# A change to a kernel

A Trainium2 kernel in raw Bass for eight cores. Each change is traced through the code before it is run; then its result is given, and at the end why.

## The inputs

From the reference program:

~~~python
kernel_name = 'mk_seq_postln_d1_jaxref_2048_a02b2d'
def setup_inputs(seed: int = 0):
    np.random.seed(seed)
    _w = jnp.asarray
    def _L0_attn_setup():
        import jax, jax.numpy as jnp
        import numpy as np
        B, S, D, H = (4, 2048, 2048, 16)
        DH = D // H
        key = jax.random.key(seed)
        ks = jax.random.split(key, 11)
        p = 0.02
        return {'x': jax.random.normal(ks[0], (B, S, D), jnp.float32), 'Wq': jax.random.normal(ks[1], (D, D), jnp.float32) * p, 'bq': jax.random.normal(ks[2], (D,), jnp.float32) * p, 'Wk': jax.random.normal(ks[3], (D, D), jnp.float32) * p, 'bk': jax.random.normal(ks[4], (D,), jnp.float32) * p, 'Wv': jax.random.normal(ks[5], (D, D), jnp.float32) * p, 'bv': jax.random.normal(ks[6], (D,), jnp.float32) * p, 'Wo': jax.random.normal(ks[7], (D, D), jnp.float32) * p, 'bo': jax.random.normal(ks[8], (D,), jnp.float32) * p, 'spiral_weight': jax.random.normal(ks[9], (H,), jnp.float32), 'helix_rotation': jax.random.normal(ks[10], (D,), jnp.float32)}
    _L0_attn_in = _L0_attn_setup()
    def _L0_ffn_setup():
        import jax, jax.numpy as jnp
        import numpy as np
        L, N, E, H, K = (2048, 8, 2048, 8192, 8)
        key = jax.random.key(seed)
        ks = jax.random.split(key, 6)
        return {'x': jax.random.normal(ks[0], (L, N, E), dtype=jnp.float32), 'proj1': jax.random.normal(ks[1], (H, E), dtype=jnp.float32) * 0.02, 'proj1_bias': jax.random.normal(ks[2], (H,), dtype=jnp.float32) * 0.02, 'proj2': jax.random.normal(ks[3], (E, H), dtype=jnp.float32) * 0.02, 'proj2_bias': jax.random.normal(ks[4], (E,), dtype=jnp.float32) * 0.02, 'gate_w': jax.random.normal(ks[5], (E, K), dtype=jnp.float32)}
    _L0_ffn_in = _L0_ffn_setup()
    _d = {
        "L0_attn_x": _L0_attn_in["x"],
        "L0_attn_Wq": _L0_attn_in["Wq"],
        "L0_attn_bq": _L0_attn_in["bq"],
        "L0_attn_Wk": _L0_attn_in["Wk"],
        "L0_attn_bk": _L0_attn_in["bk"],
        "L0_attn_Wv": _L0_attn_in["Wv"],
        "L0_attn_bv": _L0_attn_in["bv"],
        "L0_attn_Wo": _L0_attn_in["Wo"],
        "L0_attn_bo": _L0_attn_in["bo"],
        "L0_attn_spiral_weight": _L0_attn_in["spiral_weight"],
        "L0_attn_helix_rotation": _L0_attn_in["helix_rotation"],
        "L0_ffn_proj1": _L0_ffn_in["proj1"],
        "L0_ffn_proj1_bias": _L0_ffn_in["proj1_bias"],
        "L0_ffn_proj2": _L0_ffn_in["proj2"],
        "L0_ffn_proj2_bias": _L0_ffn_in["proj2_bias"],
        "L0_ffn_gate_w": _L0_ffn_in["gate_w"],
    }
    _x0 = _d["L0_attn_x"]
    _d["L0_attn_x"] = jax.random.normal(jax.random.fold_in(jax.random.key(seed), 1), (4, 2048, 2048), dtype=_x0.dtype)
    del _x0
    return _d
~~~

## The kernel

This version passes the check below. Parts that the changes do not touch are left out, as marked.

~~~python
import contextlib
import math
import numpy as np
import concourse.bass as bass
import concourse.mybir as mybir
from concourse.bass_utils import run_bass_kernel_spmd
F32 = mybir.dt.float32
BF16 = mybir.dt.bfloat16
AF = mybir.ActivationFunctionType
ALU = mybir.AluOpType
AX = mybir.AxisListType
PI = math.pi
RSQRT_DH = 1.0 / math.sqrt(128.0)
EPS = 1e-5
NRING = 6
G_P2 = 64
def ring(n):
    return n if n < 2 else (n - 2) % NRING
def ring_full(n):
    return 16 if n < 2 else 16 * ((n - 2) // NRING + 1)
V_SEQ = ([(0, b) for b in range(8)] + [(1, b) for b in range(8)]
         + [(0, b) for b in range(8, 16)] + [(1, b) for b in range(8, 16)]
         + [(c, b) for c in (2, 3) for b in range(16)])
V_POS = {cb: n for n, cb in enumerate(V_SEQ)}
V_JOBS = [4, 3, 3, 2, 3, 3, 3, 3, 4, 4, 4, 4, 4, 0, 0, 0]
def jobs(h):
    return 6 + V_JOBS[h] if h < 13 else 7 if h == 13 else 5 if h == 14 else 0
def job(h, j):
    if h == 13 and j == 6:
        return "k", 15, 0
    if h == 14:
        return ("k", 15, j + 1) if j < 3 else ("q", 15, j - 3)
    if j < 4:
        return "k", h + 1, j
    if j < 6:
        return "q", h + 1, j - 4
    return ("v",) + V_SEQ[20 + sum(V_JOBS[:h]) + j - 6]
def job_ends(h, j):
    if h < 13:
        return (16 * j + 15) // jobs(h)
    return (16 * j + 15) // 8 if j < 6 else 15
def begun(h, tc):
    n = jobs(h) * tc if h < 13 else 8 * tc if h == 14 or tc < 12 else 48 + 4 * tc
    return min(n, 16 * jobs(h))
JOBS = [(h, j) for h in range(16) for j in range(jobs(h))]
JOB_BANK = {job(h, j): 6 + n % 2 for n, (h, j) in enumerate(JOBS)}
def norm_step(h):
    return 13 if h in (3, 13) else 12
def turn(h, tc):
    return 18 * h - (h > 0) + tc + (h > 0 and tc > 2) + (h < 15 and tc > norm_step(h))
def build():
    nc = bass.Bass("TRN2", target_bir_lowering=False)
    xtc = nc.dram_tensor("xtc", [16, 128, 2048], F32, kind="ExternalInput").ap()
    xn = nc.dram_tensor("xn", [1024, 2048], F32, kind="ExternalInput").ap()
    wqt = nc.dram_tensor("wqt", [16, 128, 2048], F32, kind="ExternalInput").ap()
    wkt = nc.dram_tensor("wkt", [16, 128, 2048], F32, kind="ExternalInput").ap()
    wvc = nc.dram_tensor("wvc", [16, 128, 2048], F32, kind="ExternalInput").ap()
    won = nc.dram_tensor("won", [16, 128, 2048], F32, kind="ExternalInput").ap()
    p1t = nc.dram_tensor("p1t", [64, 128, 2048], F32, kind="ExternalInput").ap()
    p2n = nc.dram_tensor("p2n", [4, 16, 128, 2048], F32, kind="ExternalInput").ap()
    bvr = nc.dram_tensor("bvr", [1, 2048], F32, kind="ExternalInput").ap()
    bor = nc.dram_tensor("bor", [1, 2048], F32, kind="ExternalInput").ap()
    b2r = nc.dram_tensor("b2r", [1, 2048], F32, kind="ExternalInput").ap()
    b1b = nc.dram_tensor("b1b", [128, 64], F32, kind="ExternalInput").ap()
    consts = nc.dram_tensor("consts", [128, 68], F32, kind="ExternalInput").ap()
    xbo_scr = nc.dram_tensor("xbo_scr", [1024, 2048], F32, kind="Internal").ap()
    x1_scr = nc.dram_tensor("x1_scr", [1024, 2048], F32, kind="Internal").ap()
    r2_scr = nc.dram_tensor("r2_scr", [1024, 512], F32, kind="Internal").ap()
    out = nc.dram_tensor("out", [1024, 2048], F32, kind="ExternalOutput").ap()
    with contextlib.ExitStack() as ctx:
        def sbuf(name, shape, dt, **kw):
            return ctx.enter_context(nc.sbuf_tensor(name, shape, dt, **kw))
        def sem(name):
            return ctx.enter_context(nc.semaphore(name))
        H = sbuf("H", [128, 65536], BF16, is_transpose_dest=True)
        X = sbuf("X", [128, 16384], BF16, is_transpose_dest=True)
        W = sbuf("W", [128, NRING * 2048], BF16)
        wslab = [W[:, i * 2048:(i + 1) * 2048] for i in range(NRING)]
        b2_bc = sbuf("b2_bc", [128, 2048], F32)
        bo_bc = sbuf("bo_bc", [128, 2048], F32)
        ln_st = [sbuf(f"ln_st{i}", [128, 24 if i < 7 else 30], F32) for i in range(8)]
        ln_mv = [sbuf(f"ln_mv{i}", [128, 2], F32) for i in range(8)]
        ln_cols = sbuf("ln_cols", [128, 24], F32)
        ln_sd, ln_rs, ln_nm = [[ln_cols[:, k * 8 + i:k * 8 + i + 1] for i in range(8)]
                               for k in range(3)]
        eps_sb = sbuf("eps_sb", [128, 1], F32)
        pool_a = [H[:, 49152 + i * 1024:49152 + (i + 1) * 1024] for i in range(16)]
        kbuf2 = [X[:, i * 2048:(i + 1) * 2048] for i in range(2)]
        qbuf = [X[:, 4096 + i * 1024:5120 + i * 1024] for i in range(2)]
        pbuf = [X[:, 6144 + i * 1024:7168 + i * 1024] for i in range(3)]
        acc = X[:, 9216:11264].bitcast(F32)
        rec = X[:, 11264:13312].bitcast(F32)
        avraw = X[:, 13312:15360].bitcast(F32)
        rec15 = H[:, 28672:30720].bitcast(F32)
        avraw15 = H[:, 30720:32768].bitcast(F32)
        sq_q = X[:, 15360:16384]
        wk = [wslab[0], H[:, 63488:65536]]
        wv1 = [H[:, 55296 + i * 2048:57344 + i * 2048] for i in range(4)]
        part = [X[:, i * 1024:(i + 1) * 1024].bitcast(F32) for i in range(16)]
        hl = b2_bc[:, 0:1024].bitcast(BF16)
        bv_bc = [b2_bc[:, 1024 + i * 512:1536 + i * 512] for i in range(2)]
        wo_sb = ([H[:, 32768 + i * 2048:32768 + (i + 1) * 2048] for i in range(4)]
                 + wslab[2:6] + [H[:, 16384 + i * 2048:18432 + i * 2048] for i in range(6)]
                 + [H[:, 12288 + i * 2048:14336 + i * 2048] for i in range(2)])
        xb = [H[:, i * 4096:(i + 1) * 4096].bitcast(F32) for i in range(3)]
        x1bf = [H[:, 40960 + i * 2048:40960 + (i + 1) * 2048] for i in range(2)]
        p1_own = [H[:, 45056 + i * 2048:47104 + i * 2048] for i in range(2)]
        hid = [H[:, i * 1024:(i + 1) * 1024] for i in range(64)]
        x1ld = [bo_bc[:, i * 512:(i + 1) * 512] for i in range(4)]
# ... lines 110 to 122 left out
        cw_sb = sbuf("cw_sb", [128, 16], F32)
        sinv = sbuf("sinv", [128, 16], F32)
        cosv = sbuf("cosv", [128, 16], F32)
        qsc = sbuf("qsc", [128, 16], F32)
        bqs = sbuf("bqs", [128, 16], F32)
        bks = sbuf("bks", [128, 16], F32)
        b1_sb = sbuf("b1_sb", [128, 64], F32)
        ones_sq_sb = sbuf("ones_sq_sb", [128, 128], BF16)
        onesf_sb = sbuf("onesf_sb", [128, 128], F32)
        xpieces = sbuf("xpieces", [128, 1024], F32)
        xpiece = [xpieces[:, i * 512:(i + 1) * 512] for i in range(2)]
        kbuf = [kbuf2[i % 2] for i in range(15)] + [xpieces[:].bitcast(BF16)]
        nmax = sbuf("nmax", [128, 2], F32)
        nsel = sbuf("nsel", [128, 8], F32)
        nbc = sbuf("nbc", [128, 2], F32)
        nprod = sbuf("nprod", [128, 1], F32)
        nroot = sbuf("nroot", [128, 1], F32)
        half_sb = sbuf("half_sb", [128, 1], F32)
        warm = sbuf("warm", [128, 1], F32)
        neg_b = sbuf("neg_b", [128, 16], F32)
        ps = ctx.enter_context(nc.psum_tensor("ps", [128, 4096], F32))
        bank = [ps[:, i * 512:(i + 1) * 512] for i in range(8)]
        pair = [ps[:, 0:1024], ps[:, 1024:2048]]
        ps_av = ps[:, 2048:3072]
        s_bias, s_late = sem("s_bias"), sem("s_late")
        s_bo = sem("s_bo")
        s_bv = [sem("s_bv0"), sem("s_bv1")]
        s_b2 = sem("s_b2")
        s_xt = [sem(f"s_xt{i}") for i in range(8)]
        s_x = [sem(f"s_x{i}") for i in range(16)]
        s_xp = [sem("s_xp0"), sem("s_xp1")]
        s_xbo = [sem("s_xbo0"), sem("s_xbo1")]
        s_wk = [sem("s_wk0"), sem("s_wk1")]
        s_wq = sem("s_wq")
        s_wv = [sem(f"s_wv{i}") for i in range(4)]
        s_wv1 = [sem(f"s_wv1{i}") for i in range(4)]
        s_w = [sem(f"s_w{i}") for i in range(NRING)]
        s_own = [sem("s_own0"), sem("s_own1")]
        s_wo = [sem(f"s_wo{i}") for i in range(16)]
        s_wl = [sem(f"s_wl{i}") for i in range(4)]
        s_xb = [sem(f"s_xb{i}") for i in range(3)]
        s_x1w = [sem(f"s_x1w{i}") for i in range(3)]
        s_x1r = [sem(f"s_x1r{i}") for i in range(4)]
        s_r2w = sem("s_r2w")
        s_r2r = sem("s_r2r")
        s_out = sem("s_out")
        pe_k, pe_q, pe_v = sem("pe_k"), sem("pe_q"), sem("pe_v")
        pe_part, d_part = sem("pe_part"), sem("d_part")
        pe_nsum, pe_nall = sem("pe_nsum"), sem("pe_nall")
        pe_sc, pe_av, pe_den = sem("pe_sc"), sem("pe_av"), sem("pe_den")
        pe_wo = sem("pe_wo")
        pe_f1, pe_p2, pe_f2 = sem("pe_f1"), sem("pe_p2"), sem("pe_f2")
        pe_last = sem("pe_last")
        a_trig, a_k, a_q = sem("a_trig"), sem("a_k"), sem("a_q")
        a_ksq, a_qsq, a_exp = sem("a_ksq"), sem("a_qsq"), sem("a_exp")
        a_av, a_den = sem("a_av"), sem("a_den")
        a_sd1, a_x1 = sem("a_sd1"), sem("a_x1")
        a_gelu, a_sd2 = sem("a_gelu"), sem("a_sd2")
        a_out = sem("a_out")
        d_trig, d_const, d_v = sem("d_trig"), sem("d_const"), sem("d_v")
        d_nsel, d_nprod = sem("d_nsel"), sem("d_nprod")
        d_acc, d_hl, d_norm = sem("d_acc"), sem("d_hl"), sem("d_norm")
        d_xbo, d_r1 = sem("d_xbo"), sem("d_r1")
        d_mv1, d_x1bf = sem("d_mv1"), sem("d_x1bf")
        d_r2, d_mv2, d_nm2 = sem("d_r2"), sem("d_mv2"), sem("d_nm2")
        d_out = sem("d_out")
        g_root, g_negb = sem("g_root"), sem("g_negb")
        g_out = sem("g_out")
        def x_t(c, i):
            return H[:, c * 8192 + i * 512:c * 8192 + (i + 1) * 512]
        def v_blk(c, b):
            o = 32768 + (c % 2) * 8192 + b * 512
            return H[:, o:o + 512]
        def half(i, n=1024):
            return slice(i * n, (i + 1) * n)
        block = ctx.enter_context(nc.Block())
        @block.sync
        def _(e):
            e.dma_start(out=consts_sb[:], in_=consts[:]).then_inc(s_bias, 16)
            def load_bv(c):
                e.dma_start(out=bv_bc[c % 2],
                            in_=bvr[:, half(c, 512)].to_broadcast([128, 512]),
                            ).then_inc(s_bv[c % 2], 16)
            load_bv(0)
            load_bv(1)
            e.wait_ge(d_v, 18)
            e.dma_start(out=b1_sb[:], in_=b1b[:]).then_inc(s_late, 16)
            e.dma_start(out=bo_bc[:], in_=bor.to_broadcast([128, 2048]),
                        ).then_inc(s_bo, 16)
            for i in range(33):
                if i == 5:
# ... lines 214 to 236 left out
            e.wait_ge(d_v, 64)
            e.wait_ge(pe_den, 16)
            e.dma_start(out=b2_bc[:], in_=b2r.to_broadcast([128, 2048])).then_inc(s_b2, 16)
            x1t = X[:].rearrange("p (i c) -> p i c", c=1024)
            for s in range(8):
# ... lines 242 to 254 left out
            def x1_load(n):
                p, s = divmod(n, 8)
                e.dma_start(out=x1ld[n % 4],
                            in_=x1_scr[s * 128:(s + 1) * 128, half(p, 512)],
                            ).then_inc(s_x1r[n % 4], 16)
# ... lines 260 to 271 left out
                            ).then_inc(s_r2r, 16)
            for s in range(8):
                rows = slice(s * 128, (s + 1) * 128)
                if s < 4:
                    e.wait_ge(d_r2, 25 + s)
                    x1_load(28 + s)
                e.wait_ge(d_out, 2 * s + 1)
                e.dma_start(out=out[rows, 1536:2048], in_=r2[3][s]).then_inc(s_out, 16)
                e.wait_ge(g_out, s + 1)
                e.dma_start(out=out[rows, 1024:1536], in_=r2[2][s]).then_inc(s_out, 16)
                e.wait_ge(d_out, 2 * s + 2)
                e.dma_start(out=out[rows, 512:1024], in_=r2[1][s]).then_inc(s_out, 16)
            e.wait_ge(s_out, 512)
        @block.gpsimd
        def _(e):
            def load(dst, src, done):
                e.dma_start(out=dst, in_=src, max_dma_last_dim=8192).then_inc(done, 16)
            for g in range(4):
                load(H[:, half(g, 2048)], xtc[g], s_x[g])
                load(wslab[2 + g], wvc[g], s_wv[g])
                load(H[:, half(4 + g, 2048)], xtc[4 + g], s_x[4 + g])
                load(wv1[g], wvc[4 + g], s_wv1[g])
            load(wk[0], wkt[0], s_wk[0])
            load(wslab[1], wqt[0], s_wq)
            for i in range(8, 16):
                load(H[:, half(i, 2048)], xtc[i], s_x[i])
            load(wk[1], wkt[1], s_wk[1])
            for h in range(16):
                if h < 15:
                    if h < 14:
                        e.wait_ge(pe_k, 4 * (h + 1))
                        load(wk[h % 2], wkt[h + 2], s_wk[h % 2])
                    e.wait_ge(pe_q, 2 * (h + 1))
                    load(wslab[1], wqt[h + 1], s_wq)
                e.wait_ge(d_nprod, h + 1)
                e.tensor_tensor(nroot[:], nprod[:], half_sb[:], ALU.pow).then_inc(g_root, 1)
                e.wait_ge(g_root, h + 1)
                e.tensor_single_scalar(neg_b[:, h:h + 1], nroot[:], -1.0,
                                       ALU.mult).then_inc(g_negb, 1)
                if h == 1:
                    e.wait_ge(pe_v, 24)
                    for g in range(4):
                        load(wslab[2 + g], wvc[8 + g], s_wv[g])
                if h == 9:
                    e.wait_ge(pe_v, 48)
                    for g in range(4):
                        load(wslab[2 + g], wvc[12 + g], s_wv[g])
                if h == 12:
                    e.wait_ge(pe_av, 192)
                    for d in range(4):
                        load(wo_sb[d], won[d], s_wo[d])
                if h == 13:
                    e.wait_ge(pe_v, 64)
                    for d in range(4, 8):
                        load(wo_sb[d], won[d], s_wo[d])
                if h == 14:
                    e.wait_ge(pe_k, 64)
# ... lines 329 to 331 left out
            for d in range(14, 16):
                load(wo_sb[d], won[d], s_wo[d])
            def slab(n, src):
                load(wslab[ring(n)], src, s_w[ring(n)])
            for n in range(2):
                slab(n, p1t[n])
# ... lines 338 to 363 left out
        def _(t):
            def k_mm(h, c, i, b):
                return t.matmul(bank[b], wk[h % 2][:, half(i, 128)], x_t(c, i),
                                start=(i == 0), stop=(i == 15))
            def q_mm(c, i, b):
                return t.matmul(bank[b], wslab[1][:, half(i, 128)], x_t(c, i),
                                start=(i == 0), stop=(i == 15))
            def v_mm(c, blk, i, b, i0=0, i1=16):
                w = wv1[i // 4] if c == 1 else wslab[2 + i // 4]
                return t.matmul(bank[b], x_t(blk // 4, i)[:, half(blk % 4, 128)],
                                w[:, half(i % 4, 512)],
                                start=(i == i0), stop=(i == i1 - 1))
            def norm_sums(h, dst):
                t.wait_ge(a_ksq, 2 * (h + 1))
                t.wait_ge(a_qsq, 2 * (h + 1))
                for c in range(4):
                    t.matmul(dst[32 * c:32 * c + 32, 0:512], ones_sq_sb[:, 0:32],
                             hl[:, half(c, 512)], start=True, stop=True)
                for c in range(4):
                    ins = t.matmul(dst[32 * c:32 * c + 32, 512:768],
                                   ones_sq_sb[:, 0:32], sq_q[:, half(c, 256)],
                                   start=True, stop=True)
                ins.then_inc(pe_nsum, 1)
            def norm_all(h, dst):
                t.wait_ge(d_nsel, h + 1)
                t.matmul(dst[:, 0:8], onesf_sb[:], nsel[:], start=True,
                         stop=True).then_inc(pe_nall, 1)
            for g in range(4):
# ... lines 392 to 407 left out
            def k_job(c, b):
                for i in range(16):
                    if i % 4 == 0:
                        t.wait_ge(s_x[4 * c + i // 4], 16)
                    ins = k_mm(0, c, i, b)
                ins.then_inc(pe_k, 1)
            def q_job(c, b):
                for i in range(16):
                    ins = q_mm(c, i, b)
                ins.then_inc(pe_q, 1)
            def v_job(blk, b, i0=0, i1=16):
                for i in range(i0, i1):
                    ins = v_mm(0, blk, i, b)
                if i1 == 16:
                    ins.then_inc(pe_v, 1)
# ... lines 423 to 446 left out
            def filler(h, u):
                j, i = divmod(u, 16)
                kind, hd, c = job(h, j)
                b = JOB_BANK[job(h, j)]
                if i == 0:
# ... lines 452 to 454 left out
                    else:
# ... lines 456 to 460 left out
                        else:
                            t.wait_ge(d_v, V_POS[hd2, c2] + 1)
                if kind == "k":
                    if c == 0 and i == 0:
                        t.wait_ge(s_wk[hd % 2], 16 * (hd // 2 + 1))
                    ins = k_mm(hd, c, i, b)
                    if i == 15:
                        ins.then_inc(pe_k, 1)
                elif kind == "q":
                    if c == 0 and i == 0:
                        t.wait_ge(s_wq, 16 * (hd + 1))
                    ins = q_mm(c, i, b)
                    if i == 15:
                        ins.then_inc(pe_q, 1)
                else:
                    if hd >= 2 and c == 0 and i % 4 == 0:
                        t.wait_ge(s_wv[i // 4], 16 * hd)
                    ins = v_mm(hd, c, i, b)
                    if i == 15:
                        ins.then_inc(pe_v, 1)
            def fill(h, u0, u1):
                for u in range(u0, u1):
                    filler(h, u)
            def p_v(n):
                h, tc = divmod(n, 16)
                t.wait_ge(a_exp, n + 1)
                if tc == 0 and h > 0:
                    t.wait_ge(a_av, h)
                if h % 4 == 0 and tc in (0, 12, 13, 14, 15):
                    t.wait_ge(d_v, V_POS[h // 4, max(11, tc)] + 1)
                for sc in range(2):
                    ins = t.matmul(bank[4 + sc], v_blk(h // 4, tc)[:, half(h % 4, 128)],
                                   pbuf[n % 3][:, half(sc, 512)],
                                   start=(tc == 0), stop=(tc == 15))
                ins.then_inc(pe_av, 1)
            def denom(h, dst):
                t.wait_ge(d_hl, h + 1)
                for sc in range(2):
                    for part in range(2):
                        ins = t.matmul(dst[:, half(sc, 512)], ones_sq_sb[:],
                                       hl[:, half(2 * part + sc, 512)],
                                       start=(part == 0), stop=(part == 1))
                ins.then_inc(pe_den, 1)
            def wo_ready(d):
                t.wait_ge(s_wo[d], 16)
                t.wait_ge(d_norm, d + 1)
            def wo_mm(s, d, c):
                ins = t.matmul(bank[s * 4 + c], pool_a[d][:, half(s, 128)],
                               wo_sb[d][:, half(c, 512)], start=(d == 0), stop=(d == 15))
                if d == 15:
                    ins.then_inc(pe_wo, 1)
            def wo_fill(d):
                wo_ready(d)
                for c in (2, 3):
                    wo_mm(1, d, c)
            for h in range(16):
                t.wait_ge(a_k, 4 * (h + 1))
                t.wait_ge(a_q, 2 * (h + 1))
                for tc in range(16):
                    n = 16 * h + tc
                    k = turn(h, tc)
                    if n == 1:
                        t.wait_ge(d_nprod, 1)
                    elif tc == 3 and h > 0:
                        t.wait_ge(a_exp, n)
                    elif tc == 4 and h > 0:
                        t.wait_ge(a_den, h)
                    elif tc == norm_step(h) + 1 and h < 15:
                        t.wait_ge(a_exp, n)
# ... lines 530 to 579 left out
            for d in range(14):
                for c in (0, 1):
                    wo_mm(1, d, c)
                if d == 5:
                    t.wait_ge(a_exp, 256)
                    denom(15, pair[1])
            t.wait_ge(a_den, 16)
            for d in range(14):
                for c in (2, 3):
# ... lines 589 to 672 left out
        def _(a):
            a.wait_ge(d_trig, 1)
            a.activation(out=sinv[:], in_=w_sb[:], func=AF.Sin)
            a.drain()
            a.activation(out=cosv[:], in_=cw_sb[:], func=AF.Sin).then_inc(a_trig, 1)
            a.activation(out=warm[:], in_=eps_sb[:], func=AF.Exp)
            a.wait_ge(d_const, 1)
            def k_out(h, c):
                a.wait_ge(pe_k, 4 * h + c + 1)
                a.activation(out=kbuf[h][:, half(c, 512)], in_=k_from(h, c),
                             func=AF.Identity, scale=sinv[:, h:h + 1],
                             bias=bks[:, h:h + 1]).then_inc(a_k, 1)
            def q_out(h, c):
                a.wait_ge(pe_q, 2 * h + c + 1)
                a.activation(out=qbuf[h % 2][:, half(c, 512)], in_=q_from(h, c),
                             func=AF.Identity, scale=qsc[:, h:h + 1],
                             bias=bqs[:, h:h + 1]).then_inc(a_q, 1)
            def k_from(h, c):
                return bank[(0, 1, 6, 7)[c] if h == 0 else JOB_BANK["k", h, c]]
            def q_from(h, c):
                return bank[2 + c if h == 0 else JOB_BANK["q", h, c]]
            def k_square(h, i):
                a.wait_ge(a_k, 4 * h + 2 * i + 2)
                a.activation(out=hl[:, half(i)], in_=kbuf[h][:, half(i)],
                             func=AF.Square).then_inc(a_ksq, 1)
            def q_square(h, c0, c1):
                a.wait_ge(a_q, 2 * h + c1)
                a.activation(out=sq_q[:, c0 * 512:c1 * 512],
                             in_=qbuf[h % 2][:, c0 * 512:c1 * 512],
                             func=AF.Square).then_inc(a_qsq, c1 - c0)
            def p_v_out(h):
                a.wait_ge(pe_av, 16 * (h + 1))
                if 0 < h < 15:
                    a.wait_ge(d_norm, h)
                a.activation(out=avraw if h < 15 else avraw15, in_=ps_av, func=AF.Copy).then_inc(a_av, 1)
            def denom_out(h, src):
                a.wait_ge(pe_den, h + 1)
                a.activation(out=rec if h < 15 else rec15, in_=src, func=AF.Copy).then_inc(a_den, 1)
            a.wait_ge(d_v, 16)
            k_out(0, 0)
            k_out(0, 1)
            k_square(0, 0)
            q_out(0, 0)
            q_out(0, 1)
            q_square(0, 0, 2)
            k_out(0, 2)
            k_out(0, 3)
            k_square(0, 1)
            for h in range(16):
                for tc in range(16):
                    n = 16 * h + tc
                    if tc == 0:
                        a.wait_ge(g_negb, h + 1)
                    if n >= 3:
                        a.wait_ge(pe_av, n - 2)
                        a.wait_ge(d_acc, n - 2)
                    a.wait_ge(pe_sc, n + 1)
                    a.activation(out=pbuf[n % 3], in_=pair[turn(h, tc) % 2], func=AF.Exp,
                                 bias=neg_b[:, h:h + 1]).then_inc(a_exp, 1)
                    if tc == 0 and h > 0:
                        p_v_out(h - 1)
                    if tc == 2 and h > 0:
                        denom_out(h - 1, pair[(turn(h, 2) + 1) % 2])
                    for j in range(jobs(h)):
                        kind, hd, c = job(h, j)
                        if job_ends(h, j) == tc and kind == "k":
                            if (hd, c) == (15, 0):
                                a.wait_ge(s_xbo[0], 256)
                                a.wait_ge(s_xbo[1], 256)
                            k_out(hd, c)
                        if job_ends(h, j) == tc and kind == "q":
                            q_out(hd, c)
                    if h < 15:
# ... lines 746 to 757 left out
            for s in range(8):
                a.wait_ge(d_mv1, s + 1)
                a.activation(out=ln_sd[s][:], in_=ln_mv[s][:, 1:2], func=AF.Sqrt,
                             bias=eps_sb[:]).then_inc(a_sd1, 1)
                a.wait_ge(d_x1bf, s + 1)
                a.activation(out=xb[s % 3], in_=xb[s % 3], func=AF.Identity,
                             scale=ln_rs[s][:], bias=ln_nm[s][:]).then_inc(a_x1, 1)
            a.wait_ge(s_late, 16)
            for ho in range(64):
                a.wait_ge(pe_f1, ho + 1)
                if ho == 0:
                    a.wait_ge(s_x1w[0], 48)
                    a.wait_ge(s_x1w[1], 48)
                    a.wait_ge(s_x1w[2], 32)
                a.activation(out=hid[ho], in_=ps[:, half(ho % 4)], func=AF.Gelu,
                             bias=b1_sb[:, ho:ho + 1]).then_inc(a_gelu, 1)
            for s in range(8):
                a.wait_ge(d_mv2, s + 1)
                a.activation(out=ln_sd[s][:], in_=ln_mv[s][:, 1:2], func=AF.Sqrt,
                             bias=eps_sb[:]).then_inc(a_sd2, 1)
                a.wait_ge(d_nm2, s + 1)
                a.activation(out=r2[0][s], in_=r2[0][s], func=AF.Identity,
                             scale=ln_rs[s][:], bias=ln_nm[s][:]).then_inc(a_out, 1)
                a.wait_ge(a_out, s + 1)
# ... lines 782 to 784 left out
        def _(v):
            v.memset(eps_sb[:], EPS)
            v.memset(half_sb[:], 0.5)
            v.memset(ones_sq_sb[:], 1.0)
            v.memset(onesf_sb[:], 1.0)
            v.wait_ge(s_bias, 16)
# ... lines 791 to 812 left out
            def v_out(c, blk, b):
                v.wait_ge(pe_v, V_POS[c, blk] + 1)
                if c >= 2 and blk == 0:
                    v.wait_ge(s_bv[c % 2], 32)
                    v.wait_ge(pe_av, 64 * (c - 1))
                v.tensor_add(v_blk(c, blk), bank[b], bv_bc[c % 2]).then_inc(d_v, 1)
            def norm_pick(h, src):
                v.wait_ge(pe_nsum, h + 1)
                v.tensor_reduce(nmax[:, 0:1], src[:, 0:512], AX.X, ALU.max)
                v.tensor_reduce(nmax[:, 1:2], src[:, 512:768], AX.X, ALU.max)
                v.drain()
                v.tensor_scalar(nsel[:, 0:4], pick4_sb, nmax[:, 0:1], None, ALU.mult)
                v.tensor_scalar(nsel[:, 4:8], pick4_sb, nmax[:, 1:2], None,
                                ALU.mult).then_inc(d_nsel, 1)
            def norm_out(h, src):
                v.wait_ge(pe_nall, h + 1)
                v.tensor_reduce(nbc[:], src[:, 0:8].rearrange("p (n f) -> p n f", n=2),
                                AX.X, ALU.max)
                v.drain()
                if h > 0:
                    v.wait_ge(g_root, h)
                v.tensor_scalar(nprod[:], nbc[:, 0:1], nbc[:, 1:2], 1e-30, ALU.mult,
                                ALU.add).then_inc(d_nprod, 1)
            def recip(h, i):
                v.wait_ge(a_den, h + 1)
                r = rec if h < 15 else rec15
                v.reciprocal(r[:, half(i, 256)], r[:, half(i, 256)])
            def normalise(h):
                v.wait_ge(a_av, h + 1)
                v.drain()
                v.tensor_mul(pool_a[h], avraw if h < 15 else avraw15,
                             rec if h < 15 else rec15).then_inc(d_norm, 1)
            def add_bo(i):
                v.wait_ge(s_xp[i % 2], 16 * (i // 2 + 1))
                v.tensor_add(xpiece[i % 2], xpiece[i % 2],
                             bo_bc[:, half(i % 4, 512)]).then_inc(d_xbo, 1)
            for g in range(4):
                v.drain()
                for a in range(16):
                    c, blk = V_SEQ[a]
                    if g < 3:
                        v.wait_ge(pe_part, 16 * g + a + 1)
                    else:
                        v.wait_ge(pe_v, a + 1)
                    if g == 0 and a % 8 == 0:
                        v.wait_ge(s_bv[c], 16)
                    if g < 3:
                        v.tensor_add(part[a], bank[a % 8],
                                     bv_bc[c] if g == 0 else part[a]).then_inc(d_part, 1)
                    else:
                        v.tensor_add(v_blk(c, blk), bank[a % 8], part[a]).then_inc(d_v, 1)
            for blk in range(8, 12):
                v_out(0, blk, 4 + blk % 2)
                if blk == 10:
                    norm_pick(0, pair[1])
            norm_out(0, pair[1])
            for h in range(16):
                for tc in range(16):
                    n = 16 * h + tc
                    if tc == norm_step(h) and h < 15:
                        norm_pick(h + 1, pair[(turn(h, tc) + 1) % 2])
                    if tc == norm_step(h) + 1 and h < 15:
                        norm_out(h + 1, pair[(turn(h, tc - 1) + 1) % 2])
                    if tc == 1:
                        v.wait_ge(a_exp, n + 1)
                        v.drain()
                        v.tensor_add(acc, pbuf[(n - 1) % 3], pbuf[n % 3]).then_inc(d_acc, 2)
                    if tc > 1:
                        v.wait_ge(a_exp, n + 1)
                        v.drain()
                        v.tensor_add(acc, acc, pbuf[n % 3]).then_inc(d_acc, 1)
                    if 0 < h < 15 and 3 <= tc <= 6:
                        recip(h - 1, tc - 3)
                    if 0 < h < 15 and tc == 7:
                        normalise(h - 1)
                    if 0 < h < 12 and tc in (1, 8, 10) and (h, tc) != (11, 10):
                        if h == 1 and tc == 1:
                            v.wait_ge(s_bo, 16)
                        add_bo(3 * h - 3 + (1, 8, 10).index(tc))
                    for j in range(jobs(h)):
                        kind, c, blk = job(h, j)
                        if job_ends(h, j) == tc and kind == "v":
                            v_out(c, blk, JOB_BANK[kind, c, blk])
                    if tc == 15:
                        v.drain()
                        v.tensor_copy(hl[:, half(0)], acc)
                        v.drain()
                        v.tensor_sub(hl[:, half(1)], acc, hl[:, half(0)]).then_inc(d_hl, 1)
            for h in (14, 15):
                for i in range(4):
                    recip(h, i)
                normalise(h)
            for s in range(8):
                v.wait_ge(s_xb[s % 3], 16 * (s // 3 + 1))
                for c in range(4):
                    v.wait_ge(pe_wo, 4 * s + c + 1)
                    v.tensor_add(xb[s % 3][:, half(c, 512)], bank[(s % 2) * 4 + c],
                                 xb[s % 3][:, half(c, 512)]).then_inc(d_r1, 1)
                    v.drain()
                    v.bn_stats(ln_st[s][:, c * 6:(c + 1) * 6], xb[s % 3][:, half(c, 512)])
                v.drain()
                v.bn_aggr(ln_mv[s][:], ln_st[s][:, 0:24]).then_inc(d_mv1, 1)
                v.wait_ge(a_sd1, s + 1)
                v.reciprocal(ln_rs[s][:], ln_sd[s][:])
                v.drain()
                v.scalar_tensor_tensor(ln_nm[s][:], ln_mv[s][:, 0:1], -1.0, ln_rs[s][:],
                                       ALU.mult, ALU.mult)
                v.drain()
# ... lines 921 to 925 left out
            def add_b2(n):
                v.wait_ge(s_x1r[n % 4], 16 * (n // 4 + 1))
                v.tensor_add(x1ld[n % 4], x1ld[n % 4], b2_bc[:, half(n // 8, 512)])
            for p in range(4):
                r_p = r2a if p == 0 else r2[p]
                for s in range(8):
# ... lines 932 to 935 left out
                        v.drain()
                    elif s >= 4 and p < 3:
                        add_b2(n)
                        v.drain()
                    if p == 3 and s == 5:
                        v.wait_ge(pe_p2, 56)
                        v.tensor_add(r_p[7], bank[7], x1ld[3])
                    if p == 3 and s == 7:
                        for hf in range(2):
                            cs = half(hf, 256)
                            v.wait_ge(pe_last, hf + 1)
                            v.tensor_add(r_p[7][:, cs], bank[hf][:, 0:256], r_p[7][:, cs])
                            v.drain()
                            v.bn_stats(ln_st[7][:, 18 + hf * 6:24 + hf * 6], r_p[7][:, cs])
                    else:
                        if s < 7:
                            v.wait_ge(pe_f2, 7 * p + s + 1)
                        else:
                            v.wait_ge(pe_p2, 16 * p + 16)
                        if p == 2 and s == 0:
                            v.wait_ge(s_r2w, 128)
                        v.tensor_add(r_p[s], bank[s], x1ld[n % 4]).then_inc(d_r2, 1)
                        v.drain()
                        v.bn_stats(ln_st[s][:, p * 6:(p + 1) * 6], r_p[s])
                    if p == 3:
                        if s == 0:
                            v.wait_ge(s_r2r, 128)
                        v.drain()
                        v.bn_aggr(ln_mv[s][:], ln_st[s][:]).then_inc(d_mv2, 1)
                        v.wait_ge(a_sd2, s + 1)
                        v.reciprocal(ln_rs[s][:], ln_sd[s][:])
                        v.drain()
                        v.scalar_tensor_tensor(ln_nm[s][:], ln_mv[s][:, 0:1], -1.0,
                                               ln_rs[s][:], ALU.mult,
                                               ALU.mult).then_inc(d_nm2, 1)
                        v.drain()
                        for c in (3, 1):
                            v.tensor_scalar(r2[c][s], r2[c][s], ln_rs[s][:], ln_nm[s][:],
                                            ALU.mult, ALU.add).then_inc(d_out, 1)
    return nc
def stage_inputs(L0_attn_x, L0_attn_Wq, L0_attn_bq, L0_attn_Wk, L0_attn_bk,
                 L0_attn_Wv, L0_attn_bv, L0_attn_Wo, L0_attn_bo,
                 L0_attn_spiral_weight, L0_attn_helix_rotation,
                 L0_ffn_proj1, L0_ffn_proj1_bias, L0_ffn_proj2,
                 L0_ffn_proj2_bias, L0_ffn_gate_w):
    f = np.float32
    p2 = np.asarray(L0_ffn_proj2, f)
    def slabs(W, oc, ec):
        A = np.asarray(W, f).T
        return np.ascontiguousarray(
            A.reshape(ec, 128, oc, 128).transpose(2, 1, 0, 3)
        ).reshape(oc, 128, ec * 128)
    def chunks(A):
        return np.ascontiguousarray(
            A.reshape(4, 4, 128, 4, 512).transpose(3, 0, 2, 1, 4)
        ).reshape(16, 128, 2048)
    pick4 = np.zeros((128, 4), f)
    for n in range(4):
        pick4[32 * n, n] = 1
    def by_head(a):
        return np.asarray(a, f).reshape(16, 128).T
    consts = np.concatenate(
        [by_head(L0_attn_helix_rotation), by_head(L0_attn_bq), by_head(L0_attn_bk),
         np.tile(np.asarray(L0_attn_spiral_weight, f), (128, 1)), pick4], axis=1)
# ... lines 1000 to 1017 left out
    for c in range(8):
        b, half = divmod(c, 2)
# ... lines 1020 to 1025 left out
        in_maps.append(m)
    return in_maps
def kernel(**inputs):
    in_maps = stage_inputs(**inputs)
    nc = build()
    res = run_bass_kernel_spmd(nc, in_maps, core_ids=list(range(8)))
    out = np.empty((4, 2048, 2048), np.float32)
    for c in range(8):
        b, half = divmod(c, 2)
        out[b, half * 1024:(half + 1) * 1024, :] = res.results[c]["out"]
    return out
~~~

## The check

Each version is built for the chip and then run in the instruction-level simulator with its race detector on. The run must end, and the outputs must be finite and agree with the reference within bounds. A version can fail by a data race, a semaphore race, a deadlock, NaN or inf, wrong values, a read of memory that it has not written, or a refusal by the build. The simulator fills memory that was never written with NaN and refuses most reads of bytes that still belong to an earlier tile. The race detector takes semaphore waits and drains, with what follows from them, as order. Queue order serves between TensorE's matmuls and transposes, except in the row-tile case below; on another engine it does not order a compute instruction's write after an earlier compute instruction's read, whatever the distance. It also counts as data races, when nothing orders them, two engines on one PSUM bank and 32-partition quadrant, reads included; two matmuls from different row tiles of one tiling mode into one bank and quadrant; and two Pool instructions in which different Q7 cores both read or both write the same 16 partitions, the cores being counted from each operand's start partition. A wait on an engine's compute instruction covers its earlier compute instructions. Most reads of SBUF or PSUM bytes last written under another tensor's name are refused, padding included.

## Change 1, to the kernel above

~~~diff
--- before.py
+++ after.py
@@ -65,6 +65,7 @@
     consts = nc.dram_tensor("consts", [128, 68], F32, kind="ExternalInput").ap()
     xbo_scr = nc.dram_tensor("xbo_scr", [1024, 2048], F32, kind="Internal").ap()
     x1_scr = nc.dram_tensor("x1_scr", [1024, 2048], F32, kind="Internal").ap()
+    rec_scr = nc.dram_tensor("rec_scr", [4, 256], F32, kind="Internal").ap()
     r2_scr = nc.dram_tensor("r2_scr", [1024, 512], F32, kind="Internal").ap()
     out = nc.dram_tensor("out", [1024, 2048], F32, kind="ExternalOutput").ap()
     with contextlib.ExitStack() as ctx:
@@ -78,7 +79,8 @@
         wslab = [W[:, i * 2048:(i + 1) * 2048] for i in range(NRING)]
         b2_bc = sbuf("b2_bc", [128, 2048], F32)
         bo_bc = sbuf("bo_bc", [128, 2048], F32)
-        ln_st = [sbuf(f"ln_st{i}", [128, 24 if i < 7 else 30], F32) for i in range(8)]
+        rec4 = sbuf("rec4", [128, 256], F32)
+        ln_st = [rec4[:, i * 24:i * 24 + (24 if i < 7 else 30)] for i in range(8)]
         ln_mv = [sbuf(f"ln_mv{i}", [128, 2], F32) for i in range(8)]
         ln_cols = sbuf("ln_cols", [128, 24], F32)
         ln_sd, ln_rs, ln_nm = [[ln_cols[:, k * 8 + i:k * 8 + i + 1] for i in range(8)]
@@ -148,6 +150,7 @@
         s_bo = sem("s_bo")
         s_bv = [sem("s_bv0"), sem("s_bv1")]
         s_b2 = sem("s_b2")
+        s_rst, s_rec = sem("s_rst"), sem("s_rec")
         s_xt = [sem(f"s_xt{i}") for i in range(8)]
         s_x = [sem(f"s_x{i}") for i in range(16)]
         s_xp = [sem("s_xp0"), sem("s_xp1")]
@@ -182,6 +185,7 @@
         d_trig, d_const, d_v = sem("d_trig"), sem("d_const"), sem("d_v")
         d_nsel, d_nprod = sem("d_nsel"), sem("d_nprod")
         d_acc, d_hl, d_norm = sem("d_acc"), sem("d_hl"), sem("d_norm")
+        d_rec = sem("d_rec")
         d_xbo, d_r1 = sem("d_xbo"), sem("d_r1")
         d_mv1, d_x1bf = sem("d_mv1"), sem("d_x1bf")
         d_r2, d_mv2, d_nm2 = sem("d_r2"), sem("d_mv2"), sem("d_nm2")
@@ -297,6 +301,12 @@
                 load(H[:, half(i, 2048)], xtc[i], s_x[i])
             load(wk[1], wkt[1], s_wk[1])
             for h in range(16):
+                if h >= 2:
+                    e.wait_ge(d_rec, h - 1)
+                    e.dma_start(out=rec_scr[:], in_=rec4[0:128:32, :]).then_inc(s_rst, 16)
+                    e.wait_ge(s_rst, 16 * (h - 1))
+                    e.dma_start(out=rec, in_=rec_scr.rearrange("a b -> (a b)").unsqueeze(0)
+                                .to_broadcast([128, 1024])).then_inc(s_rec, 16)
                 if h < 15:
                     if h < 14:
                         e.wait_ge(pe_k, 4 * (h + 1))
@@ -495,6 +505,14 @@
                 ins.then_inc(pe_av, 1)
             def denom(h, dst):
                 t.wait_ge(d_hl, h + 1)
+                if h < 14:
+                    for part in range(2):
+                        for c in range(4):
+                            ins = t.matmul(dst[32 * c:32 * c + 32, 0:256], ones_sq_sb[:, 0:32],
+                                           hl[:, half(4 * part + c, 256)],
+                                           start=(part == 0), stop=(part == 1))
+                    ins.then_inc(pe_den, 1)
+                    return
                 for sc in range(2):
                     for part in range(2):
                         ins = t.matmul(dst[:, half(sc, 512)], ones_sq_sb[:],
@@ -707,7 +725,11 @@
                 a.activation(out=avraw if h < 15 else avraw15, in_=ps_av, func=AF.Copy).then_inc(a_av, 1)
             def denom_out(h, src):
                 a.wait_ge(pe_den, h + 1)
-                a.activation(out=rec if h < 15 else rec15, in_=src, func=AF.Copy).then_inc(a_den, 1)
+                if h < 14:
+                    a.activation(out=rec4[:], in_=src[:, 0:256], func=AF.Copy).then_inc(a_den, 1)
+                else:
+                    a.activation(out=rec if h < 15 else rec15, in_=src,
+                                 func=AF.Copy).then_inc(a_den, 1)
             a.wait_ge(d_v, 16)
             k_out(0, 0)
             k_out(0, 1)
@@ -839,6 +861,8 @@
                 v.reciprocal(r[:, half(i, 256)], r[:, half(i, 256)])
             def normalise(h):
                 v.wait_ge(a_av, h + 1)
+                if h < 14:
+                    v.wait_ge(s_rec, 16 * (h + 1))
                 v.drain()
                 v.tensor_mul(pool_a[h], avraw if h < 15 else avraw15,
                              rec if h < 15 else rec15).then_inc(d_norm, 1)
@@ -881,9 +905,10 @@
                         v.wait_ge(a_exp, n + 1)
                         v.drain()
                         v.tensor_add(acc, acc, pbuf[n % 3]).then_inc(d_acc, 1)
-                    if 0 < h < 15 and 3 <= tc <= 6:
-                        recip(h - 1, tc - 3)
-                    if 0 < h < 15 and tc == 7:
+                    if 0 < h < 15 and tc == 3:
+                        v.wait_ge(a_den, h)
+                        v.reciprocal(rec4[:], rec4[:]).then_inc(d_rec, 1)
+                    if 0 < h < 15 and tc == 11:
                         normalise(h - 1)
                     if 0 < h < 12 and tc in (1, 8, 10) and (h, tc) != (11, 10):
                         if h == 1 and tc == 1:
@@ -961,7 +986,7 @@
                         if s == 0:
                             v.wait_ge(s_r2r, 128)
                         v.drain()
-                        v.bn_aggr(ln_mv[s][:], ln_st[s][:]).then_inc(d_mv2, 1)
+                        v.bn_aggr(ln_mv[s][:], ln_st[s]).then_inc(d_mv2, 1)
                         v.wait_ge(a_sd2, s + 1)
                         v.reciprocal(ln_rs[s][:], ln_sd[s][:])
                         v.drain()
~~~

### Trace

1. Hunks in order.
 - DRAM scratch `rec_scr` [4, 256] F32.
 - `rec4` [128, 256] F32 replaces eight `ln_st` tensors, which become its column slices.
 - Semaphores `s_rst`, `s_rec`, `d_rec`.
 - Pool, h from 2 to 15: waits for `d_rec`, stores rows 0, 32, 64, 96 of `rec4`, then broadcasts into `rec`.
 - `denom`, h < 14: four 32-column tiles, N = 256, into the first bank of the pair.
 - `denom_out`, h < 14: copies 256 columns into `rec4`.
 - `normalise`, h < 14: also waits for `s_rec`.
 - Vector: one reciprocal at tc 3 replaces four; `normalise` moves from tc 7 to tc 11.
 - `bn_aggr` takes `ln_st[s]` without `[:]`.

2. Do the tiles compute the right sums? Tile c takes `hl[:, half(4 * part + c, 256)]`. For c = 3 that is columns 768:1024 (high part) and 1792:2048 (low part), the two pieces of queries 768..1023. Rows 96..127 each receive the sum over all 128 partitions. Row 32c goes to `rec_scr[c]`, and "(a b)" gives index 256c + b, the query number. The mapping is right.

3. Can one tile's `start=True` damage another? Per the Trainium skill's PSUM page, a first matmul clears the bank on the quadrants it writes. Each tile owns one quadrant, and its part 1 follows its part 0, so no partial sum is lost. All tiles span K = 128 rows, so there are no differing row tiles. All 128 rows of columns 0:256 are written before ACT reads `src[:, 0:256]`. Legal and complete.

4. Counts. Vector loop hv = 1..14 raises `d_rec` to hv after inverting head hv-1. Pool iteration h waits for `d_rec` h-1, which is head h-2. Its load brings `s_rec` to 16(h-1). `normalise(h-2)` in loop h-1 waits for 16((h-2)+1), the same number. First: h = 2, `d_rec` 1, `s_rst` 16, `s_rec` 16, `normalise(0)`. Middle: h = 8, `d_rec` 7, 112, `normalise(6)`. Last: h = 15, `d_rec` 14, 224, `normalise(13)`. Fourteen of each, and heads 14 and 15 keep the old path through `rec` and `rec15`.

5. Can the store to DRAM be read too early? `e.wait_ge(s_rst, 16 * (h - 1))` takes the full count before the broadcast is issued. The DMA page states that only the full count means landed, so this closes.

6. Can the next store overwrite `rec_scr` while the broadcast still reads it? The store in iteration h+1 waits for `d_rec` h, raised at tc 3 of loop h. Vector had already passed `v.wait_ge(s_rec, 16 * (h + 1))` inside `normalise(h-2)` in loop h-1, with value 16(h-1). The broadcast has finished. The same chain keeps successive increments of `s_rec` apart, and the issuer's own wait does so for `s_rst`.

7. Can the next broadcast overwrite `rec` while `tensor_mul` reads it? `d_rec` h comes from a later Vector instruction than that `tensor_mul`, and a wait on an engine's compute instruction covers its earlier compute instructions. The first broadcast overlays `part[11]` and `part[12]`; both are Vector accesses before `d_rec` 1. Ordered.

8. Can ACT overwrite `rec4` while the store reads it? `denom_out(h)` at tc 2 of loop h+1 follows `p_v_out(h)` at tc 0, which for 0 < h < 15 waits for `d_norm` h. That is `normalise(h-1)`, behind `s_rec` 16h, and that load was issued only after `s_rst` 16h. Head 1 works this way: `d_norm` 1, `s_rec` 16, `s_rst` 16. The earlier in-place reciprocal precedes `d_norm` on Vector too. Closed.

9. `rec` at head 14: `denom_out(14)` writes it from ACT in loop 15. `p_v_out(14)` waits for `d_norm` 14, hence `normalise(13)` has read it and its last DMA has landed. `recip(14, i)` then waits for `a_den` 15. Closed.

10. Does Vector's tc 11 wait close a cycle? Iteration h of Pool must start. Iteration h-1 before it waits for `pe_k`, `pe_q` and `d_nprod` h, which are met around loop h-2 tc 13. Special waits: `pe_v` 24 in iteration 1 equals 20 + 4, after loop 0; `pe_v` 48 in iteration 9 equals 20 + 28, after loop 8; `pe_av` 192 in iteration 12 is head 11's last P.V; `pe_v` 64 in iteration 13 equals 20 + 44, after loop 12. Each comes before tc 11 of the loop that needs the next iteration.

11. The tightest is iteration 14: `pe_k` 64 must be met before `normalise(13)` at tc 11 of loop 14. Keys c = 1..3 of head 15 are jobs 0..2 of loop 14, and the last ends at (32 + 15) // 8 = 5. The lines after that wait are left out; query 15 ends at tc 9, so a wait for it would be met as well. `d_nprod` 15 comes from loop 13. In the other direction, iteration h waits for `d_nprod` h+1 only after its DMAs. No cycle appears.

12. Does the later `normalise` starve anyone? ACT wants `d_norm` h-1 at tc 0 of loop h, after tc 11 of loop h-1. `wo_ready(d)` wants `d_norm` d+1. The placement of `wo_fill` is left out, but `d_norm` 14 still arrives in loop 14. `pool_a` is written later than before for heads 0 to 13, so readers of the overlaid `wv1` gain time.

13. `ln_st` slices: i = 7 spans columns 168..197, inside 256; slice 6 ends at 168. `bn_stats` into `rec4` follows `normalise(13)`, whose `s_rec` wait proves the last store finished. Every column that `bn_aggr` reads is written by `bn_stats`, under the name `rec4`.

14. Space: `rec4` takes 1024 bytes and the old tensors took 792, so growth is 232 bytes. Printed tensors: 204800 for H, X, W, `b2_bc`, `bo_bc`; 4096 `xpieces`; 1024 `rec4`; about 2.3 KiB of small ones with padding and the 68-column constants. That is near 212300 of about 212,800. Lines 110 to 122 are left out, so the total is not exact; a small risk stays.

15. Operands: both DMAs are F32 to F32, so there is no cast. The SBUF source steps partitions in dim 0 only, and the broadcast repeats only its source. The destination is a plain [128, 1024] pattern. Vector and ACT operands are ordinary, and Pool touches no PSUM.

16. Weighing: the riskiest new access is ACT's rewrite of `rec4` against the store still reading it, closed by `a.wait_ge(d_norm, h)` in `p_v_out` together with the `s_rec` wait in `normalise`. No fault was found; what remains is SBUF space and the unseen Pool lines. The forecast is a pass.

Verdict before the run: it passes the check (chance of passing: 87 in 100).

### Result

The version passed the check. It also gave the right result on a Trainium2 chip.

## Why change 1 passed

A near version deadlocked:

~~~text
DeadlockException: Deadlock detected!
simulate(): machine quiescent with 5 timeline(s) still parked — deadlock:
  Core 0: PL waits for DVE, DVE waits for ACT, ACT waits for PL.
  Core 0: PL is stuck at I-402 (EventSemaphore, just before kernel.py:306): d_rec (Sem224) is 0 and must be >= 1. DVE I-12488 (Reciprocal, kernel.py:910) would add 1, but comes 13 instructions after I-12475, where DVE is stuck; 13 more instructions would add to it.
[cut]
~~~

From that version to this one:

~~~diff
--- before.py
+++ after.py
@@ -302,8 +302,8 @@
             load(wk[1], wkt[1], s_wk[1])
             for h in range(16):
-                if 0 < h < 15:
-                    e.wait_ge(d_rec, h)
+                if h >= 2:
+                    e.wait_ge(d_rec, h - 1)
                     e.dma_start(out=rec_scr[:], in_=rec4[0:128:32, :]).then_inc(s_rst, 16)
-                    e.wait_ge(s_rst, 16 * h)
+                    e.wait_ge(s_rst, 16 * (h - 1))
                     e.dma_start(out=rec, in_=rec_scr.rearrange("a b -> (a b)").unsqueeze(0)
                                 .to_broadcast([128, 1024])).then_inc(s_rec, 16)
~~~

The easiest thing to break is the exponentials' bias chain. At tc 0 of loop h, ACT runs `a.wait_ge(g_negb, h + 1)`. That count comes from Pool's iteration h, after its DMAs. Vector raises `d_rec` h only at tc 3 of loop h, behind `v.wait_ge(a_exp, n + 1)` and `v.wait_ge(a_den, h)`.

The near version put `e.wait_ge(d_rec, h)` ahead of the bias in the same iteration. At h = 1 Pool needs `d_rec` 1. Vector needs ACT's work of loop 1, and ACT needs `g_negb` 2, which Pool has not reached. The message shows this ring: `d_rec` is 0 and must be 1, and PL, DVE and ACT wait on each other. It does not name the ACT and DVE waits; `g_negb` and `a_exp` are the likely ones.

The passing version has `if h >= 2:` and `e.wait_ge(d_rec, h - 1)`. Iteration 1 sends `g_negb` 2 with no such wait. Iteration 2 needs `d_rec` 1 from loop 1, while `g_negb` 3 is due only in loop 2. The last case is iteration 15 with `d_rec` 14 from loop 14. `normalise(h-1)` at tc 11 of loop h still gets its data, since Pool's iteration h+1 brings `s_rec` to 16h.

The deciding rule, from the code and the message, is that Pool's in-order stream must not hold a wait whose producer depends on a later instruction of that stream.

The trace in hindsight. The forecast was right. Steps 10 and 11 decided it on deadlock, but only partly. They followed Pool's earlier waits to `normalise` and ended "No cycle appears" without naming ACT's wait for `g_negb`, the likely link in the near version's ring. Step 4 had the right one-iteration offset but used it only to match counts. Steps 6 to 8 close the reuse of `rec_scr`, `rec` and `rec4` soundly. The result settles the space doubt of step 14, which rested partly on left-out lines, and the doubt in step 11 about the unseen Pool lines after `pe_k` 64. Step 12 also left the placement of `wo_fill` open, and the run ended there too.

To carry over. When a wait is added to an engine's in-order stream, list what that engine issues after it and check that the wait's producer needs none of it, here `d_rec` against `g_negb` at the first trip.
